# A change to a kernel

A Trainium2 kernel in raw Bass. Each change is traced through the code before it is run; then its result is given, and at the end why.

## The inputs

From the reference program:

~~~python
kernel_name = 'mk_macaron_d4_jaxref_r8_278f67'
~~~

The reference program's inputs, by name, type and shape:

~~~text
L0_attn_x: float32 [1, 2048, 128]
L0_attn_Wq: float32 [128, 1024]
L0_attn_Wk: float32 [128, 256]
L0_attn_Wv: float32 [128, 256]
L0_attn_Wconv: float32 [1536, 4]
L0_attn_Wa: float32 [128, 16]
L0_attn_Walpha: float32 [128, 16]
L0_attn_Wb: float32 [128, 4]
L0_attn_A_log: float32 [16]
L0_attn_dt_bias: float32 [16]
L0_attn_norm_w: float32 [64]
L0_attn_Wo: float32 [1024, 128]
L0_ffn_router_w: float32 [8, 128]
L0_ffn_router_b: float32 [8]
L0_ffn_expert_w: float32 [8, 128, 128]
L0_ffn_expert_b: float32 [8, 128]
L1_attn_W_in: float32 [128, 384]
L1_attn_b_in: float32 [384]
L1_attn_W_out: float32 [128, 128]
L1_attn_b_out: float32 [128]
L1_ffn_rw1: float32 [128, 128]
L1_ffn_rb1: float32 [128]
L1_ffn_rw2: float32 [128, 8]
L1_ffn_rb2: float32 [8]
L1_ffn_we1: float32 [8, 128, 512]
L1_ffn_be1: float32 [8, 512]
L1_ffn_we2: float32 [8, 512, 128]
L1_ffn_be2: float32 [8, 128]
L2_attn_guidance_trajectories: float32 [64, 128]
L2_ffn_router_gate: float32 [8, 128]
L2_ffn_w_gate: float32 [8, 512, 128]
L2_ffn_router_up: float32 [8, 128]
L2_ffn_w_up: float32 [8, 512, 128]
L2_ffn_router_down: float32 [8, 512]
L2_ffn_w_down: float32 [8, 128, 512]
L3_attn_a: float32 [128]
L3_attn_b: float32 [128]
L3_attn_w_out: float32 [128, 128]
L3_attn_b_out: float32 [128]
L3_ffn_router_w: float32 [128, 16]
L3_ffn_wg_r: float32 [16, 128, 32]
L3_ffn_wu_r: float32 [16, 128, 32]
L3_ffn_wd_r: float32 [16, 32, 128]
L3_ffn_wg_s: float32 [2, 128, 64]
L3_ffn_wu_s: float32 [2, 128, 64]
L3_ffn_wd_s: float32 [2, 64, 128]
~~~

## The kernel

This version passes the check below. Parts that the changes do not touch are left out, as marked.

~~~python
import numpy as np
import concourse.bass as bass
from concourse import mybir
from contextlib import ExitStack
F32 = mybir.dt.float32
BF16 = mybir.dt.bfloat16
ACT = mybir.ActivationFunctionType
ALU = mybir.AluOpType
AX = mybir.AxisListType
P = 128
D = 128
T = 2048
TB = 512
NB = T // TB
TPB = TB // P
# ... lines 16 to 18 left out
ROUTERS = 2
EXPERTS = 8
SLOT_TILES = 2 * TPB + EXPERTS - 1
# ... lines 22 to 25 left out
        self.sem, self.start = sem, LEAD
    def at(self, n):
        return n + (self.start + 1)
class Later:
    def __init__(self, counter, by):
        self.counter, self.by, self.sem = counter, by, counter.sem
    def at(self, n):
        return self.counter.at(n + self.by)
# ... lines 34 to 46 left out
        self.bank = [psum[:, b * TB:(b + 1) * TB] for b in range(8)]
# ... lines 48 to 506 left out
        at = (i * TPB + j) * ROUTERS + r
        return bass.IndirectOffsetOnAxis(ap=self.d.row[:, n, at:at + 1], axis=0)
    def pool_scatter(self, pool, n, first=0, end=4 * TPB, when=None):
        k, step = self.k, 0
        pool.wait_ge(self.placed.sem, self.placed.at(n))
        pool.wait_ge(self.tokens_out.sem, self.tokens_out.at(n))
        for step in range(first, end):
# ... lines 514 to 528 left out
        self.tiles, self.last, self.base = (t(n, [P, W]) for n in ("tiles", "last", "base"))
# ... lines 530 to 545 left out
        self.tiles, self.last, self.base = (t(n, [P, E]) for n in ("tiles", "last", "base"))
# ... lines 547 to 553 left out
        self.k, self.gather, self.mix, self.turn, self.add, self.added, self.passed = k, gather, mix, turn, add, added, passed
# ... lines 555 to 588 left out
        self.norm = Norm(k, st, self.xn, variance_bank=banks[0], later=norm_later, early=(stage in ("A1", "L1", "L2")),
                         centre_bank=centre_bank, copied_later=copied_later)
# ... lines 591 to 603 left out
    def pe(self, pe, step, n=0):
# ... lines 605 to 635 left out
    def act(self, act, step, n=0):
# ... lines 637 to 665 left out
    def dve(self, dve, step, n=0):
# ... lines 667 to 678 left out
class Opening:
# ... lines 680 to 688 left out
    def clear_slots(self, sp):
        k = self.k
        for rows in k.slot_rows + k.linear_rows[0] + k.linear_rows[1]:
            sp.dma_start(rows.rearrange("(t p) d -> p t d", p=P),
                         k.probs[:, 0:SLOT_TILES * D].rearrange("p (t d) -> p t d", d=D)).then_inc(k.stored, 16)
# ... lines 694 to 699 left out
    def dve(self, dve):
        k, left = self.k, self.expert_b
        dve.wait_ge(self.weights_here, 16)
        for part in range(3):
            dve.tensor_copy(k.expert_b_parts[:, part, :], left)
            dve.drain()
            if part < 2:
                dve.tensor_tensor(self.bias_rest[:, :], left, k.expert_b_parts[:, part, :], ALU.subtract)
                dve.drain()
                left = self.bias_rest[:, :]
# ... lines 710 to 719 left out
        for step in range(steps):
# ... lines 721 to 723 left out
        for step in range(steps):
# ... lines 725 to 727 left out
        for step in range(steps):
# ... lines 729 to 752 left out
def top1_ffn(k, w, loads=(), begun=False, follows=None, opening=None):
    nc, E = k.nc, 8
    with ExitStack() as s:
# ... lines 756 to 759 left out
        norm = Norm(k, st, xn, variance_bank=5)
        route = Route(k, st, "route", E, 1, 1, "all", rows, bias=w["router_b"])
        spread, scale, used = (k.counter(x) for x in ("spread", "scaled", "expert_used"))
        y_ready, x_done = k.counter("y_ready"), k.counter("x_done")
        spread_to = [k.bank[2], k.bank[3], k.bank[6]]
        bank_y = [k.bank[4], k.bank[7]]
        EXPERTS = NB * E
        block = s.enter_context(nc.Block())
        k.loads += len(loads)
        ahead = follows(k, st, later=NB, banks=(5,)) if follows else None
# ... lines 770 to 778 left out
        def _(pe):
# ... lines 780 to 808 left out
            def expert(n, e):
# ... lines 810 to 816 left out
                if e == 0 and n > 1:
                    pe.wait_ge(x_done.sem, x_done.at(n - 2))
# ... lines 819 to 875 left out
        def _(dve):
# ... lines 877 to 904 left out
            def add_to_x(n):
                dve.wait_ge(y_ready.sem, y_ready.at(n))
                xb = k.x[:, bass.ts(n, TB)]
                dve.scalar_tensor_tensor(xb, bank_y[n % 2], 0.5, xb, ALU.mult, ALU.add).then_inc(x_done.sem, 1)
# ... lines 909 to 919 left out
def sorted_silu_ffn(k, w, loads=(), begun=None, follows=None, leave=False):
    nc, C = k.nc, 4
    TILES, RING, LAST, AHEAD = SLOT_TILES, 6, NB * SLOT_TILES - 1, 2
    HIDDEN = (0, 3, 4)
    with ExitStack() as s:
# ... lines 925 to 933 left out
        norm = Norm(k, st, xn, early=True, centre_bank=5)
# ... lines 935 to 938 left out
        slots_turned, slots_out = k.counter("slots_turned"), k.counter("slots_out")
# ... lines 940 to 943 left out
        y_here, y_mixed, y_turned, x_done = (k.counter(x) for x in ("y_here", "y_mixed", "y_turned", "y_added"))
# ... lines 945 to 947 left out
        ahead = follows(k, st, later=NB, centre_bank=5, copied_later=NB, token_bank=5) if follows else None
# ... lines 949 to 959 left out
        def mix(dve, n):
            dve.wait_ge(y_here.sem, dma(y_here, 8 * (n + 1)))
            rows = y_back[:, :, :, :].rearrange("p i j d -> p (i j) d")
            share = d.share[:, n, :, :].rearrange("p i j -> p (i j)").unsqueeze(2).to_broadcast([P, 2 * TPB, D])
            dve.tensor_tensor(rows, rows, share, ALU.mult)
            dve.drain()
            dve.tensor_tensor(y_back[:, 0, :, :], y_back[:, 0, :, :], y_back[:, 1, :, :], ALU.add).then_inc(y_mixed.sem, 1)
        def turn_y(pe, n, bank):
            pe.wait_ge(y_mixed.sem, y_mixed.at(n))
            for j in range(TPB):
                mm = pe.transpose(bank[:, j * P:(j + 1) * P], y_back[:, 0, j, :], k.ident[:, :])
            mm.then_inc(y_turned.sem, 1)
        def add_to_x(dve, n, bank):
            xb = k.x[:, bass.ts(n, TB)]
            dve.wait_ge(y_turned.sem, y_turned.at(n))
            dve.scalar_tensor_tensor(xb, bank[:, :], 0.5, xb, ALU.mult, ALU.add).then_inc(x_done.sem, 1)
        @block.sync
        def _(sp):
            left = list(loads)
# ... lines 979 to 1027 left out
        def _(pool):
            def scatter(n, first, end):
                if n > 1 and first == 0:
                    for here in slots_here:
                        pool.wait_ge(here.sem, dma(here, n - 1))
                route.pool_scatter(pool, n, first, end)
# ... lines 1034 to 1052 left out
        def _(pe):
# ... lines 1054 to 1056 left out
            def prepare(n, step):
                if step == "centre":
                    pe.wait_ge(tok_out.sem, tok_out.at(n - 1))
                    norm.pe_centre(pe, n)
                elif step == "variance":
                    pe.wait_ge(route.placed.sem, route.placed.at(n - 1))
                    norm.pe_variance(pe, n)
                elif step == "spread":
                    norm.pe_spread(pe, n)
                elif step == "hidden":
                    pe.wait_ge(norm.normed.sem, norm.normed.at(n))
                    pe.matmul(k.bank[1][:, :], w["rw1"], xn[:, bass.ts(n, TB)], start=True, stop=True).then_inc(r_pre.sem, 1)
                elif step == "tokens":
                    turn_tokens(n)
                elif step == "logits":
                    pe.wait_ge(r_hid.sem, r_hid.at(n))
                    route.pe_logits(pe, w["rw2"], lambda j: router_hidden[:, j * P:(j + 1) * P])
                elif step == "by_token":
                    route.pe_by_token(pe, n)
                elif step == "rank":
                    route.pe_rank(pe, n)
            def turn_slots(n, group):
                g, a, b = groups[group]
                pe.wait_ge(slots_here[g].sem, dma(slots_here[g], n + 1))
                pe.wait_ge(slots_out.sem, slots_out.at(4 * n + g - 1))
                for t in range(a, b):
                    mm = pe.transpose(k.bank[2][:, (t - a) * P:(t - a + 1) * P], slots[:, t, :], k.ident[:, :])
                mm.then_inc(slots_turned.sem, 1)
            def first_layer(g):
# ... lines 1086 to 1090 left out
                if m % 4 == 0:
                    pe.wait_ge(slots_out.sem, slots_out.at(4 * n + m // 4))
# ... lines 1093 to 1107 left out
            def next_norm(n, step):
                if step == "centre":
                    pe.wait_ge(x_done.sem, x_done.at(n))
# ... lines 1111 to 1119 left out
            for n in range(NB):
                for m in range(TILES):
# ... lines 1122 to 1140 left out
                    elif m == 13 and n == NB - 1:
                        if ahead:
                            pe.wait_ge(ahead.norm.copied.sem, ahead.norm.copied.at(1))
                        pe.wait_ge(x_done.sem, x_done.at(NB - 3))
# ... lines 1145 to 1168 left out
        def _(act):
            def prepare(n, step):
                if step == "centre":
                    norm.act_square(act, n)
                elif step == "variance":
                    norm.act_deviation(act, n)
                elif step == "hidden":
                    act.wait_ge(r_pre.sem, r_pre.at(n))
                    act.activation(router_hidden[:, :], k.bank[1][:, :], ACT.Silu, bias=w["rb1"]).then_inc(r_hid.sem, 1)
                elif step == "tokens":
                    if n > 1:
                        act.wait_ge(put[n % 2].sem, dma(put[n % 2], 8 * (n // 2)))
                    route.act_tokens(act, n, k.bank[5])
                elif step == "logits":
                    route.act_logits_out(act, n)
                elif step == "second":
                    route.act_exp(act, n)
            def out_slots(n, group):
                g, a, b = groups[group]
                act.wait_ge(slots_turned.sem, slots_turned.at(4 * n + g))
                act.activation(turned[:, a:b, :].rearrange("p t c -> p (t c)"), k.bank[2][:, 0:(b - a) * P], ACT.Copy).then_inc(slots_out.sem, 1)
# ... lines 1190 to 1230 left out
        def _(dve):
            def prepare(n, step):
                if step == "invert":
                    norm.dve_invert(dve, n)
                elif step == "norm":
                    norm.dve_norm(dve, n)
                elif step == "first":
                    route.dve_first(dve, n)
                elif step == "second":
                    route.dve_second(dve, n)
# ... lines 1241 to 1294 left out
    k.passed({"router_pre": NB, "router_hidden": NB, "tokens_turned": NB, "tokens_out": NB, "slots_turned": 4 * NB,
              "slots_out": 4 * NB, "hidden_pre": NB * TILES, "hidden_done": NB * TILES * C, "y_ready": NB * TILES,
# ... lines 1297 to 1302 left out
    if leave:
        last = NB - 1
        return Leftover(k, lambda pool, first, end: gather(pool, last, first, end), lambda dve: mix(dve, last), lambda pe, bank: turn_y(pe, last, bank),
                        lambda dve, bank: add_to_x(dve, last, bank), x_done, mixed_passed)
    mixed_passed()
    return None
# ... lines 1309 to 1316 stand in the diff
        slots, ring, back = k.linear_slots, k.linear_out, k.linear_back
        turned = st("turned", [P, 2, 4, P])
        y = st("down_sum", [P, TPB, D])
        inter = k.probs[:, :].rearrange("p (b c t) -> p b c t", b=2, c=C)
        norm = Norm(k, st, xn, early=True, apart=True)
# ... lines 1322 to 1324 left out
        slots_turned, slots_out = k.counter("slots_turned"), k.counter("slots_out")
# ... lines 1326 to 1328 left out
        scaled, mixed, silu, product, inter_turned, inter_out = (
            k.counter("lin_" + x) for x in ("scaled", "mixed", "silu", "inter", "inter_turned", "inter_out"))
        down_made, down_used, y_turned, x_done = (k.counter(x) for x in ("lin_down_made", "lin_down_used", "lin_y_turned", "x_done"))
        block = s.enter_context(nc.Block())
        k.loads += len(loads)
        ahead = follows(k, st, later=0, banks=(7, 1), centre_bank=6, bank=7) if follows else None
        def dma(counter, n):
            return counter.start + 16 * n
        def group_of(n, r, g):
            return (n * ROUTERS + r) * 4 + g
        def group_after(n, m):
            r, t = divmod(m, SLOT_TILES)
            if t % 4 != 1:
                return None
            return (n, r, t // 4 + 1) if t // 4 < 3 else (n, 1, 0) if r == 0 else None
# ... lines 1344 to 1356 stand in the diff
                route.was_put(sp, r, n)
                if n > 0:
                    sp.wait_ge(slots_turned.sem, slots_turned.at(group_of(n - 1, r, 3)))
# ... lines 1360 to 1363 left out
            def store(n, m):
                i = n * TILES + m
                r, t = divmod(m, SLOT_TILES)
# ... lines 1367 to 1371 left out
            for r in range(ROUTERS):
                bring_slots(0, r)
            for n in range(NB):
# ... lines 1375 to 1381 left out
                if n + 1 < NB:
                    for r in range(1 if n == 0 else 0, ROUTERS):
# ... lines 1384 to 1390 left out
        def _(pool):
            def at_tile(n, m):
                pool.wait_ge(made.sem, made.at(n * TILES + m))
            def at_half(n, q):
                pool.wait_ge(down_made.sem, down_made.at(n * HALVES + q))
            def scatter(n, when):
                if n > 1:
                    for here in slots_here[0] + slots_here[1]:
                        pool.wait_ge(here.sem, dma(here, n - 1))
# ... lines 1400 to 1407 stand in the diff
                    if 4 * n + j > 1:
                        pool.wait_ge(inter_turned.sem, inter_turned.at(4 * n + j - 2))
# ... lines 1410 to 1414 left out
            late = begun.scattered < 4 * TPB
            if left:
                left.gather(pool, 0, TPB)
            route.pool_scatter(pool, 0, begun.scattered, 4 * TPB, lambda step: at_tile(0, step - begun.scattered))
# ... lines 1419 to 1428 stand in the diff
            experts = [[None] * SLOT_TILES for _ in range(ROUTERS)]
            def load_experts(n, r, a, b):
                pe.wait_ge(route.placed.sem, route.placed.at(n))
                pe.load(k.pe_tile_regs[r][a:b], d.tile_expert[0:1, n, r * 16 + a:r * 16 + b])
                experts[r][a:b] = [pe.snap(reg, min_val=0, max_val=EXPERTS - 1) for reg in k.pe_tile_regs[r][a:b]]
            def turn_slots(n, r, g):
                q = group_of(n, r, g)
# ... lines 1436 to 1441 stand in the diff
            def expand(n, m):
                i = n * TILES + m
                r, t = divmod(m, SLOT_TILES)
                q = group_of(n, r, t // 4)
                if t % 4 == 0:
# ... lines 1447 to 1453 stand in the diff
                    pe.wait_ge(left.added.sem, left.added.at(NB - 2))
                pe.matmul(k.bank[bank_of(n, m)][:, :], turned[:, q % 2, t % 4, :],
                          w["up" if r else "gate"][:, bass.ds(experts[r][t] * TB, TB)], start=True, stop=True).then_inc(made.sem, 1)
            def turn_inter(n, j):
# ... lines 1458 to 1465 stand in the diff
                    mm = pe.transpose(k.bank[0][:, c * P:(c + 1) * P], back[:, j % 2, 0, c * P:(c + 1) * P], k.ident[:, :])
# ... lines 1467 to 1480 stand in the diff
                        norm.pe_centre(pe, 2)
# ... lines 1482 to 1488 stand in the diff
                    return
                if step == 0:
                    pe.wait_ge(norm.normed.sem, norm.normed.at(n))
                    route.pe_logits(pe, w["router_gate_up"], lambda j: xn[:, n * TB + j * P:n * TB + (j + 1) * P])
                elif step == 1:
                    route.pe_by_token(pe, n)
                elif step == 2:
# ... lines 1496 to 1518 stand in the diff
                if step:
# ... lines 1520 to 1527 left out
            def down(n, q):
# ... lines 1529 to 1544 stand in the diff
                if n == NB - 2 and ahead:
                    pe.wait_ge(ahead.second.normed.sem, ahead.second.normed.at(1))
                    pe.wait_ge(ahead.route.rows_ready.sem, ahead.route.rows_ready.at(0))
                pe.wait_ge(inter_out.sem, inter_out.at(4 * n + 3))
# ... lines 1549 to 1551 left out
                down_route.pe_logits(pe, *((w["router_down"][:, c, :], lambda j, c=c: inter[:, n % 2, c, j * P:(j + 1) * P])
                                           for c in range(C)))
            load_experts(0, 0, 0, SLOT_TILES)
            for step in range(3):
                route_block(1, step)
            turn_slots(0, 0, 0)
            for kind, n in PHASES:
# ... lines 1559 to 1574 stand in the diff
                            turn_inter(*turn_at[m])
                        if ahead and n == NB - 1:
                            host(m)
                else:
                    for q in range(HALVES):
# ... lines 1580 to 1593 stand in the diff
            def out_slots(n, r, g):
                q = group_of(n, r, g)
                act.wait_ge(slots_turned.sem, slots_turned.at(q))
                act.activation(turned[:, q % 2, 0:tiles_in(g), :].rearrange("p t c -> p (t c)"), k.bank[2][:, 0:tiles_in(g) * P],
                               ACT.Copy).then_inc(slots_out.sem, 1)
            def evict(n, m):
# ... lines 1600 to 1603 left out
                act.activation(ring[:, i % RING, :], k.bank[bank_of(n, m)][:, :], ACT.Copy).then_inc(evicted.sem, 1)
            def scale_gate(n, j):
                act.wait_ge(gathered[j % 2].sem, dma(gathered[j % 2], 4 * (2 * n + j // 2 + 1)))
                act.activation(back[:, j % 2, 0, :], back[:, j % 2, 0, :], ACT.Copy,
                               scale=d.share[:, n, 0, j * ROUTERS:j * ROUTERS + 1]).then_inc(scaled.sem, 1)
# ... lines 1609 to 1611 left out
            def out_inter(n, j):
                act.wait_ge(inter_turned.sem, inter_turned.at(4 * n + j))
# ... lines 1614 to 1622 stand in the diff
                    elif m == 8:
                        norm.act_deviation(act, 2)
            def route_block(n, step):
                if n == NB:
                    return
                if step == 0:
                    route.act_logits_out(act, n)
                elif step == 2:
                    if n > 1:
# ... lines 1632 to 1638 stand in the diff
                if step:
                    ahead.act(act, step)
                if m == 14:
                    ahead.second.act_square(act, 1)
                elif m == 16:
                    ahead.second.act_deviation(act, 1)
            for step in range(3):
                route_block(1, step)
            out_slots(0, 0, 0)
            for kind, n in PHASES:
                if kind == "expand":
                    if n == 1:
                        out_slots(1, 0, 0)
                    mix_at = mixing(n)
                    for m in range(TILES):
# ... lines 1654 to 1656 left out
                        prepare(n, m)
                        if m in mix_at:
# ... lines 1659 to 1666 stand in the diff
                    for q in range(HALVES):
                        if q == 3:
                            down_route.act_logits_out(act, n)
# ... lines 1670 to 1677 stand in the diff
        @block.vector
        def _(dve):
            def mix(n, j):
                gate, gate_second, up, up_second = (back[:, j % 2, i, :] for i in range(4))
                share = lambda i, r: d.share[:, n, i, j * ROUTERS + r:j * ROUTERS + r + 1]
                dve.wait_ge(gathered[j % 2].sem, dma(gathered[j % 2], 4 * (2 * n + j // 2 + 1)))
                dve.tensor_scalar(up, up, share(0, 1), None, ALU.mult)
                dve.wait_ge(scaled.sem, scaled.at(4 * n + j))
                dve.scalar_tensor_tensor(gate, gate_second, share(1, 0), gate, ALU.mult, ALU.add).then_inc(mixed.sem, 1)
                dve.drain()
                dve.scalar_tensor_tensor(up, up_second, share(1, 1), up, ALU.mult, ALU.add)
                dve.drain()
            def multiply(n, j):
                dve.wait_ge(silu.sem, silu.at(4 * n + j))
# ... lines 1692 to 1698 stand in the diff
                for e in range(4):
                    share = down_route.comb[:, j, 4 * half + e:4 * half + e + 1]
                    here = from_bank[:, e * D:(e + 1) * D]
                    dve.drain()
                    if half == 0 and e == 0:
                        last = dve.tensor_scalar(y[:, j, :], here, share, None, ALU.mult)
                    else:
                        last = dve.scalar_tensor_tensor(y[:, j, :], here, share, y[:, j, :], ALU.mult, ALU.add)
                last.then_inc(down_used.sem, 1)
            def add_to_x(n):
                xb = k.x[:, bass.ts(n, TB)]
                dve.wait_ge(y_turned.sem, y_turned.at(n))
# ... lines 1711 to 1738 stand in the diff
                if step:
                    ahead.dve(dve, step)
# ... lines 1741 to 1744 left out
            route.dve_choose(dve, 1)
            for kind, n in PHASES:
# ... lines 1747 to 1767 stand in the diff
                        if q == 3:
                            for earlier in range(q):
                                use_down(n, earlier)
                        if q > 2:
                            use_down(n, q)
            add_to_x(NB - 1)
# ... lines 1774 to 1776 left out
    if left:
        left.passed()
# ... lines 1779 to 1784 left out
    k.passed({"slots_turned": 4 * ROUTERS * NB, "slots_out": 4 * ROUTERS * NB, "lin_made": NB * TILES, "lin_evicted": NB * TILES,
              "lin_y_turned": NB, "x_done": NB, "lin_down_made": NB * HALVES, "lin_down_used": NB * HALVES})
    k.passed({"lin_" + x: 4 * NB for x in ("scaled", "mixed", "silu", "inter", "inter_turned", "inter_out")})
def shared_routed_ffn(k, w, loads=(), begun=None, follows=None):
    nc, C = k.nc, 4
    C1 = C + 1
    with ExitStack() as s:
# ... lines 1792 to 1797 left out
        norm = Norm(k, st, xn, variance_bank=7)
# ... lines 1799 to 1802 left out
        gate_scaled, used, x_done = k.counter("scaled"), k.counter("expert_used"), k.counter("x_done")
# ... lines 1804 to 1807 left out
        ahead = follows(k, st, later=0, banks=(7,)) if follows else None
# ... lines 1809 to 1812 left out
        def routed(i, step, last=NB - 1):
# ... lines 1814 to 1828 left out
        def _(pe):
# ... lines 1830 to 1843 left out
            def down(i):
                n, c = i // C1, i % C1
                pe.wait_ge(inter_ready.sem, inter_ready.at(i))
                if c == 0:
                    pe.wait_ge(x_done.sem, x_done.at(n - 1))
# ... lines 1849 to 1917 left out
        def _(dve):
# ... lines 1919 to 1928 left out
            def add_to_x(n):
                dve.wait_ge(used.sem, used.at(n * C1 + C))
                xb = k.x[:, n * TB:(n + 1) * TB]
                dve.scalar_tensor_tensor(xb, bank_y[:, :], 0.5, xb, ALU.mult, ALU.add).then_inc(x_done.sem, 1)
# ... lines 1933 to 1956 left out
def scan_attention(k, w, follows):
    nc = k.nc
    with ExitStack() as s:
# ... lines 1960 to 1963 left out
        norm = Norm(k, st, driven, variance_bank=5)
        tanh_done, scanned = k.counter("scan_input"), k.counter("scanned")
        y_ready, x_done = k.counter("y_ready"), k.counter("x_done")
        block = s.enter_context(nc.Block())
        ahead = follows(k, st, later=0, banks=(7, 7), centre_bank=3)
# ... lines 1969 to 1972 left out
        def _(pe):
            def project(n):
                pe.wait_ge(scanned.sem, scanned.at(n))
                pe.wait_ge(x_done.sem, x_done.at(n - 2))
# ... lines 1977 to 1983 left out
            pe.wait_ge(x_done.sem, x_done.at(0))
# ... lines 1985 to 2009 left out
        def _(dve):
# ... lines 2011 to 2015 left out
            def add_to_x(n):
                dve.wait_ge(y_ready.sem, y_ready.at(n))
                xb = k.x[:, n * TB:(n + 1) * TB]
                dve.scalar_tensor_tensor(xb, k.bank[2 + n % 2 * 4][:, :], w["b_out"], xb, ALU.add,
                                         ALU.add).then_inc(x_done.sem, 1)
# ... lines 2021 to 2040 left out
def window_attention(k, w, follows=None):
    nc, G, NT = k.nc, 64, T // P
    V = P + G
    with ExitStack() as s:
# ... lines 2045 to 2066 left out
        ahead = follows(k, junk_st, later=0, norm_later=0, banks=(7, 7), centre_bank=6, bank=7, token_bank=6)
# ... lines 2068 to 2070 left out
        def two_banks(b, at=0):
# ... lines 2072 to 2074 left out
        def of(t, b):
# ... lines 2076 to 2166 left out
        def _(act):
# ... lines 2168 to 2170 left out
            def deviate(b):
# ... lines 2172 to 2176 left out
                act.activation(of(rstd, b), of(var, b), ACT.Sqrt, scale=1.0 / D, bias=k.ln_eps[:, :]).then_inc(deviation.sem, 1)
            def magnitude(b):
# ... lines 2179 to 2183 left out
                act.activation(of(mag, b), of(mag_sq, b), ACT.Sqrt).then_inc(mag_ready.sem, 1)
            def exponentials(b):
                for t in range(TPB):
                    i = tile(b, t)
                    last = act.activation(parts[:, i, P:V], parts[:, i, P:V], ACT.Exp, scale=along[:, i:i + 1],
                                          accum_out=total[:, i:i + 1])
                last.then_inc(exped.sem, 1)
            def mix(b):
                act.wait_ge(sum_ready.sem, sum_ready.at(b))
                for t in range(TPB):
                    i = tile(b, t)
                    last = act.activation(mixed[:, i, :], two_banks(b)[:, t, 0:V], ACT.Copy, scale=wsum[:, i:i + 1])
                last.then_inc(mixed_ready.sem, 1)
# ... lines 2197 to 2225 left out
        def _(dve):
# ... lines 2227 to 2238 left out
            def normalise(b):
# ... lines 2240 to 2243 left out
                for t in range(TPB):
                    i = tile(b, t)
                    last = dve.tensor_scalar(xn[:, i, :], two_banks(b)[:, t, 0:V], rstd[:, i:i + 1], None, ALU.mult)
                last.then_inc(xn_ready.sem, 1)
# ... lines 2248 to 2250 left out
            def values(b):
# ... lines 2252 to 2259 left out
                for t in range(TPB):
                    i = tile(b, t)
                    last = dve.tensor_scalar(parts[:, i, P:V], parts[:, i, P:V], blend[:, i:i + 1], None, ALU.mult)
                last.then_inc(values_ready.sem, 1)
            def invert_sums(b):
# ... lines 2265 to 2267 left out
                dve.reciprocal(of(wsum, b), of(wsum, b)).then_inc(sum_ready.sem, 1)
            def add_to_x(b):
                dve.wait_ge(out_ready.sem, out_ready.at(b))
                xb = k.x[:, b * TB:(b + 1) * TB]
                dve.tensor_tensor(xb, k.bank[4][:, :], xb, ALU.add).then_inc(done.sem, 1)
# ... lines 2273 to 2316 left out
def softmax_attention(k, w, scratch, follows=None):
    nc = k.nc
    HEADS, HD, GH = 16, 8, 4
# ... lines 2320 to 2329 left out
    with ExitStack() as s:
# ... lines 2331 to 2342 left out
        norm = Norm(k, early, xn, early=True)
# ... lines 2344 to 2375 left out
        ahead = follows(k, Carve(k.big_low[:, 0:8 * TB]), later=0, banks=(1, 6), apart=6, token_bank=0, copied_later=NB) if follows else None
# ... lines 2377 to 2382 left out
        with nc.Block() as block:
# ... lines 2384 to 2472 left out
            def _(pool):
# ... lines 2474 to 2482 left out
                def split_max(i):
# ... lines 2484 to 2486 left out
                    left = neg_max[:, :]
                    for part in range(3):
                        pool.tensor_copy(max_parts[:, part * n:(part + 1) * n], left)
                        pool.drain()
                        if part < 2:
                            pool.tensor_tensor(max_rest[:, :], left, max_parts[:, part * n:(part + 1) * n], ALU.subtract)
                            pool.drain()
                            left = max_rest[:, :]
                    pool.drain().then_inc(max_split.sem, 1)
                def values(g):
# ... lines 2497 to 2499 left out
                    for half in range(2):
                        at = slice(half * KT // 2, (half + 1) * KT // 2)
                        last = pool.tensor_tensor(v_group[g % 2][:, at, :, 0:HD],
                                                  v_all[half][:, :, g * 32:(g + 1) * 32].rearrange("p t (h d) -> p t h d", d=HD),
                                                  bias.unsqueeze(1).to_broadcast([P, KT // 2, GH, HD]), ALU.add)
                    last.then_inc(v_ready.sem, 1)
# ... lines 2506 to 2538 left out
            def _(pe):
                def item(n, which):
# ... lines 2541 to 2551 left out
                    into = k.bank[2 + at % 4]
                    tokens = xn[:, n * TB:(n + 1) * TB]
                    if which < 2:
                        pe.matmul(into[:, :], w["row_k" if which == 0 else "row_q"], tokens, start=True, stop=True).then_inc(row_pre.sem, 1)
                    elif which < 4:
                        pe.matmul(into[:, :], w["qk"][:, which - 2, :], tokens, start=True, stop=True).then_inc(pre.sem, 1)
# ... lines 2558 to 2645 left out
                for i in range(STEPS):
                    for m in range(TILES_OF):
# ... lines 2648 to 2654 left out
                        if h == 2:
                            if kt == PROJECT_AT + 1 and more:
                                if i > 0:
                                    pe.wait_ge(x_done.sem, x_done.at(i - 1))
# ... lines 2659 to 2755 left out
            def _(dve):
# ... lines 2757 to 2761 left out
                def row_highest(m):
                    i, hp, qt, kb = pair_at(m)
                    dve.wait_ge(row_scores.sem, row_scores.at(m))
                    into = highest[:, i % 2, :, kb:kb + 1].rearrange("p (h q) o -> p h (q o)", q=TPB)[:, 2 * hp:2 * hp + 2, qt:qt + 1]
                    dve.tensor_reduce(into, k.row_pair[hp].rearrange("p (h t) -> p h t", h=2), AX.X, ALU.max).then_inc(row_max.sem, 1)
# ... lines 2767 to 2781 left out
                def add_to_x(i):
                    dve.wait_ge(y_ready.sem, y_ready.at(i))
                    xb = k.x[:, i % QB * TB:(i % QB + 1) * TB]
                    if i // QB < GROUPS - 1:
                        last = dve.tensor_tensor(xb, k.bank[7][:, :], xb, ALU.add)
                    else:
                        last = dve.scalar_tensor_tensor(xb, k.bank[7][:, :], w["out_bias"], xb, ALU.add, ALU.add)
                    last.then_inc(x_done.sem, 1)
# ... lines 2790 to 2836 left out
class GateTables:
# ... lines 2838 to 2910 left out
    def sp_keep(self, sp, i):
        sp.wait_ge(self.dve_step.sem, self.dve_step.at(3 * i + 2))
        for rows, t in zip(self.by_head, (self.since, self.steps)):
            sp.dma_start(rows[self.of(i), :, :].rearrange("c h t -> (c h) t"), t[:, i, :]).then_inc(self.rows_kept.sem, 16)
# ... lines 2915 to 2919 left out
class ChunkTiles:
    def __init__(self, k, scratch, by_head):
        G, R, HD, PAIRS = 4, 4, 64, 2
# ... lines 2923 to 2969 left out
    TILES, KTILE = 12, 8
    st = Carve(k.big_high[:, 0:TAPS_AT])
    ring = [st(f"xn{b}", [P, 3 + TB]) for b in range(2)]
    norm = Norm(k, st, None, ring=[xn[:, 3:] for xn in ring])
# ... lines 2974 to 3162 left out
def run_chunks(k, w, tables, tiles, follows):
    nc = k.nc
    G, R, HD, PAIRS = 4, 4, 64, 2
# ... lines 3166 to 3175 left out
     o_turned, oT_ready, y_ready, x_done) = (k.counter(n) for n in names)
# ... lines 3177 to 3191 left out
        ahead = follows(k, local, later=0, norm_later=0, banks=(7, 1), centre_bank=6, bank=4)
        ahead.second.bank0 = k.bank[0]
# ... lines 3194 to 3529 left out
            def add_to_x(c):
                dve.wait_ge(y_ready.sem, y_ready.at(c))
                xb = k.x[:, bass.ts(c, CH)]
                dve.tensor_tensor(xb, k.bank[7][:, 0:CH], xb, ALU.add).then_inc(x_done.sem, 1)
# ... lines 3534 to 3645 left out
            "before": np.triu(np.full((P, P), 1 / P, f), 1), "tile_no": np.tile(np.arange(16, dtype=f)[None], (P, 1)),
# ... lines 3647 to 3726 left out
    where, at = {}, 0
# ... lines 3728 to 3739 left out
        step = -(-cols // pieces) if cols > pieces * P else cols
# ... lines 3741 to 3748 left out
def build(nc, dram, where, x_in, x_out, stages=STAGES):
    with ExitStack() as stack:
# ... lines 3751 to 3778 left out
        k.centre, k.mean, k.ident, k.ln_eps, k.before, k.tile_no = (
            piece("const", n) for n in ("centre", "mean", "ident", "ln_eps", "before", "tile_no"))
# ... lines 3781 to 3808 left out
        here, weights_here, x_here, select_here = (stack.enter_context(nc.semaphore(n)) for n in (
# ... lines 3810 to 3914 left out
~~~

## The check

Each version is built for the chip and then run in the instruction-level simulator with its race detector on. The run must end, and the outputs must be finite and agree with the reference within bounds. A version can fail by a data race, a semaphore race, a deadlock, NaN or inf, wrong values, a read of memory that it has not written, or a refusal by the build. The simulator fills memory that was never written with NaN and refuses most reads of bytes that still belong to an earlier tile. The race detector takes semaphore waits and drains, with what follows from them, as order. Queue order serves between TensorE's matmuls and transposes, except in the row-tile case below; on another engine it does not order a compute instruction's write after an earlier compute instruction's read, whatever the distance. It also counts as data races, when nothing orders them, two engines on one PSUM bank and 32-partition quadrant, reads included; two matmuls from different row tiles of one tiling mode into one bank and quadrant; and two Pool instructions in which different Q7 cores both read or both write the same 16 partitions, the cores being counted from each operand's start partition. A wait on an engine's compute instruction covers its earlier compute instructions. Most reads of SBUF or PSUM bytes last written under another tensor's name are refused, padding included.

## Change 1, to the kernel above

~~~diff
--- before.py
+++ after.py
@@ -1309,8 +1309,9 @@
 def sorted_linear_ffn(k, w, loads=(), begun=None, follows=None, left=None):
     nc, C, HALVES, RING = k.nc, 4, 2 * TPB, 6
     TILES = ROUTERS * SLOT_TILES
+    ROUTE_AT, RANK_STEP = (-3, 0, 15, 0), (5, 5, 5, 7)
     PHASES = (("expand", 0), ("expand", 1), ("down", 0), ("expand", 2), ("down", 1), ("expand", 3), ("down", 2), ("down", 3))
-    BANKS = 5
+    BANKS, DOWN_BANKS, TURN_AFTER = 5, ((2, 3, 4, 5, 6, 7, 3, 4), (2, 5, 6, 7, 3, 4, 2, 5)), 5
     with ExitStack() as s:
         st = lambda name, shape, dt=F32: s.enter_context(nc.sbuf_tensor(k.fresh(name), shape, dt))
         xn, d = k.xn, k.linear_desk
@@ -1344,13 +1345,19 @@
         def tiles_in(g):
             return min(4, SLOT_TILES - 4 * g)
         def mixing(n):
-            return {12: (n - 1, 0), 17: (n - 1, 1), 25: (n - 1, 2)} if n > 0 else {}
+            at = {0: (), NB - 2: (14, 20, 27)}.get(n, (10, 18, 26))
+            return {m: (n - 1, j) for j, m in enumerate(at)}
         def mixing_down(n):
-            last = {3: (NB - 1, 0), 4: (NB - 1, 1), 6: (NB - 1, 2)} if n == NB - 2 else {}
-            return {1: (n, TPB - 1), **last}
+            last = {NB - 2: {2: (NB - 1, 0), 5: (NB - 1, 1)}, NB - 1: {0: (NB - 1, 2)}}
+            return {**last.get(n, {}), 1: (n, TPB - 1)}
+        def turning(n):
+            late = [mixing(n + 1)[m] for m in mixing(n + 1) if m + TURN_AFTER >= TILES] if n + 1 < NB else []
+            return {**{q + 1: of for q, of in mixing_down(n).items()}, **{0: of for of in late}}
         def bank_of(n, m):
-            return 3 + m % (3 if ahead and n == NB - 1 else BANKS)
-        last_half = lambda bank: max(q for q in range(HALVES) if 3 + q % BANKS == bank)
+            return 3 + (m + 2) % (3 if ahead and n == NB - 1 else BANKS)
+        def down_bank(n, q):
+            return DOWN_BANKS[n == NB - 1][q]
+        last_half = lambda n, bank: max(q for q in range(HALVES) if down_bank(n, q) == bank)
         @block.sync
         def _(sp):
             def bring_slots(n, r):
@@ -1400,8 +1407,8 @@
                 route.pool_scatter(pool, n, 0, 4 * TPB, when)
             def gather(n, when):
                 step = 0
-                for j, r in ((0, 0), (1, 0), (0, 1), (1, 1), (2, 0), (2, 1), (3, 0), (3, 1)):
-                    if j < 2:
+                for j, r in ((j, r) for j in range(TPB) for r in range(ROUTERS)):
+                    if j == 0:
                         for i in range(RING):
                             upto = [t for t in range(SLOT_TILES * (r + 1)) if t % RING == i]
                             pool.wait_ge(stored[i].sem, dma(stored[i], n * TILES // RING + len(upto)))
@@ -1419,10 +1426,11 @@
             scatter(1, lambda step: at_tile(0, 8 + step * 4 // 3 if late else 4 + step * 8 // 5))
             for n in range(1, NB):
                 gather(n - 1, lambda step: at_tile(n, min(2 * step, TILES - 1)))
-                if n + 1 < NB:
-                    scatter(n + 1, lambda step: at_half(n - 1, step // 2 - 1) if step > 1 else None)
                 if left and n == 1:
                     left.gather(pool, TPB, 2 * TPB)
+                    scatter(n + 1, lambda step: at_half(n - 1, step * 3 // 8))
+                elif n + 1 < NB:
+                    scatter(n + 1, lambda step: at_half(n - 1, step // 2 - 1) if step > 1 else None)
             gather(NB - 1, lambda step: at_half(NB - 2, step // 2 - 1) if step > 1 else None)
         @block.tensor
         def _(pe):
@@ -1436,6 +1444,8 @@
                 pe.wait_ge(slots_here[r][g].sem, dma(slots_here[r][g], n + 1))
                 if q > 0:
                     pe.wait_ge(slots_out.sem, slots_out.at(q - 1))
+                if n > 1 and (r, g) == (0, 0):
+                    pe.wait_ge(down_used.sem, down_used.at((n - 2) * HALVES))
                 for t in range(tiles_in(g)):
                     mm = pe.transpose(k.bank[2][:, t * P:(t + 1) * P], slots[:, r, 4 * g + t, :], k.ident[:, :])
                 mm.then_inc(slots_turned.sem, 1)
@@ -1447,7 +1457,7 @@
                     pe.wait_ge(slots_out.sem, slots_out.at(q))
                 width = 3 if ahead and n == NB - 1 else BANKS
                 if m < BANKS and n > 1:
-                    pe.wait_ge(down_used.sem, down_used.at((n - 2) * HALVES + last_half(bank_of(n, m))))
+                    pe.wait_ge(down_used.sem, down_used.at((n - 2) * HALVES + last_half(n - 2, bank_of(n, m))))
                 if n == 1 or m >= width:
                     pe.wait_ge(evicted.sem, evicted.at(i - width))
                 if left and i == 2:
@@ -1458,8 +1468,8 @@
                 pe.wait_ge(product.sem, product.at(4 * n + j))
                 if j == 0 and n < 2:
                     pe.wait_ge(route.tokens_out.sem, route.tokens_out.at(n + 2))
-                elif (n, j) in ((2, 0), (NB - 1, TPB - 1)):
-                    pe.wait_ge(x_done.sem, x_done.at(1 if n == 2 else 2))
+                elif (n, j) == (2, 0):
+                    pe.wait_ge(x_done.sem, x_done.at(1))
                 else:
                     pe.wait_ge(inter_out.sem, inter_out.at(4 * n + j - 1))
                 for c in range(C):
@@ -1467,14 +1477,16 @@
                 mm.then_inc(inter_turned.sem, 1)
             def turn_y(n):
                 pe.wait_ge(down_used.sem, down_used.at(n * HALVES + HALVES - 1))
-                pe.wait_ge(inter_out.sem, inter_out.at((3, 7, 14, 15)[n]))
+                pe.wait_ge(inter_out.sem, inter_out.at((3, 7, 15, 15)[n]))
+                if n == NB - 1:
+                    pe.wait_ge(x_done.sem, x_done.at(n - 1))
                 for j in range(TPB):
                     mm = pe.transpose(k.bank[0][:, j * P:(j + 1) * P], y[:, j, :], k.ident[:, :])
                 mm.then_inc(y_turned.sem, 1)
             def prepare(n, m):
                 if n == 2:
                     last_norm(m)
-                route_block(n + 1, m - (-3 if n == 0 else 11 if n == 2 else 0))
+                route_block(n + 1, m - ROUTE_AT[n])
                 if n == 0:
                     if m == 6:
                         pe.wait_ge(route.tokens_out.sem, route.tokens_out.at(1))
@@ -1482,7 +1494,7 @@
                     elif m == 8:
                         pe.wait_ge(route.placed.sem, route.placed.at(1))
                         norm.pe_variance(pe, 2)
-                    elif m == 10:
+                    elif m == 12:
                         norm.pe_spread(pe, 2)
             def route_block(n, step):
                 if n == NB:
@@ -1496,23 +1508,23 @@
                     if n > 1:
                         pe.wait_ge(norm.copied.sem, norm.copied.at(n))
                     route.pe_tokens(pe, n, k.bank[0], xn)
-                elif step == 5:
+                elif step == RANK_STEP[n]:
                     route.pe_rank(pe, n)
             def last_norm(m):
-                if m == 1:
-                    turn_y(0)
-                elif left and m == 3:
+                if left and m == 1:
                     pe.wait_ge(down_route.shifted.sem, down_route.shifted.at(0))
                     left.turn(pe, k.bank[1])
-                elif m == 5:
+                elif m == 6:
+                    turn_y(0)
+                elif m == 8:
                     if left:
                         left.wait(pe)
                     pe.wait_ge(x_done.sem, x_done.at(0))
                     norm.pe_centre(pe, 3)
-                elif m == 7:
+                elif m == 10:
                     pe.wait_ge(down_route.shifted.sem, down_route.shifted.at(0))
                     norm.pe_variance(pe, 3)
-                elif m == 9:
+                elif m == 13:
                     norm.pe_spread(pe, 3)
             def host(m):
                 step = {5: "centre", 8: "variance", 11: "spread", 15: "logits", 17: "by_token", 24: "turn"}.get(m)
@@ -1529,16 +1541,20 @@
                 j, half = divmod(q, 2)
                 if half == 0:
                     pe.wait_ge(inter_out.sem, inter_out.at(4 * n + j))
-                if q >= BANKS:
-                    pe.wait_ge(down_used.sem, down_used.at(n * HALVES + q - BANKS))
+                bank = down_bank(n, q)
+                mine = [earlier for earlier in range(q) if down_bank(n, earlier) == bank]
+                if mine:
+                    pe.wait_ge(down_used.sem, down_used.at(n * HALVES + mine[-1]))
                 elif n == NB - 1:
-                    pe.wait_ge(down_used.sem, down_used.at((n - 1) * HALVES + last_half(3 + q)))
+                    pe.wait_ge(down_used.sem, down_used.at((n - 1) * HALVES + last_half(n - 1, bank)))
+                elif bank == 2:
+                    pe.wait_ge(slots_out.sem, slots_out.at(group_of(n + 1, 1, 3)))
                 else:
-                    into = [m for m in range(TILES) if bank_of(n + 1, m) == 3 + q]
+                    into = [m for m in range(TILES) if bank_of(n + 1, m) == bank]
                     if into:
                         pe.wait_ge(evicted.sem, evicted.at((n + 1) * TILES + into[-1]))
                 for c in range(C):
-                    mm = pe.matmul(k.bank[3 + q % BANKS][:, :], inter[:, n % 2, c, j * P:(j + 1) * P],
+                    mm = pe.matmul(k.bank[bank][:, :], inter[:, n % 2, c, j * P:(j + 1) * P],
                                    w["down"][:, c, half * TB:(half + 1) * TB], start=(c == 0), stop=(c == C - 1))
                 mm.then_inc(down_made.sem, 1)
             def down_logits(n):
@@ -1559,16 +1575,16 @@
                 if kind == "expand":
                     if n == 1:
                         turn_slots(1, 0, 0)
-                    turn_at = {m + 3: of for m, of in mixing(n).items()}
+                    turn_at = {m + TURN_AFTER: of for m, of in mixing(n).items()}
                     for m in range(TILES):
-                        if m in (3, 7, 11):
-                            load_experts(n, 1, (m - 3) // 4 * 5, (m - 3) // 4 * 5 + 5)
-                        elif m in (20, 24, 28) and n + 1 < NB:
-                            load_experts(n + 1, 0, (m - 20) // 4 * 5, (m - 20) // 4 * 5 + 5)
+                        if m < SLOT_TILES and m % 2 == 0:
+                            load_experts(n, 1, m, min(m + 2, SLOT_TILES))
+                        elif n == 0 and m >= SLOT_TILES and m % 2:
+                            load_experts(1, 0, m - SLOT_TILES, min(m - SLOT_TILES + 2, SLOT_TILES))
                         if group_after(n, m):
                             turn_slots(*group_after(n, m))
                         expand(n, m)
-                        if n == 3 and m == 2:
+                        if n == 3 and m == 6:
                             turn_y(1)
                         prepare(n, m)
                         if m in turn_at:
@@ -1580,14 +1596,16 @@
                         if q == 3:
                             down_logits(n)
                         down(n, q)
+                        if n + 2 < NB and q < 5:
+                            load_experts(n + 2, 0, 3 * q, 3 * q + 3)
+                        if n + 2 < NB and q == 6:
+                            turn_slots(n + 2, 0, 0)
                         if q == 3:
                             down_route.pe_by_token(pe, n)
-                        elif q == 0 and n == NB - 1:
-                            turn_y(n - 1)
-                        if q == 6 and n + 2 < NB:
-                            turn_slots(n + 2, 0, 0)
-                        if q - 1 in mixing_down(n):
-                            turn_inter(*mixing_down(n)[q - 1])
+                            if n == NB - 1:
+                                turn_y(n - 1)
+                        if q in turning(n):
+                            turn_inter(*turning(n)[q])
             turn_y(NB - 1)
         @block.scalar
         def _(act):
@@ -1614,9 +1632,9 @@
                 act.activation(inter[:, n % 2, :, j * P:(j + 1) * P], k.bank[0][:, :].rearrange("p (c t) -> p c t", c=C),
                                ACT.Copy).then_inc(inter_out.sem, 1)
             def prepare(n, m):
-                if n == 2 and m in (5, 7):
-                    (norm.act_square if m == 5 else norm.act_deviation)(act, 3)
-                route_block(n + 1, m - (-3 if n == 0 else 11 if n == 2 else 0))
+                if n == 2 and m in (8, 10):
+                    (norm.act_square if m == 8 else norm.act_deviation)(act, 3)
+                route_block(n + 1, m - ROUTE_AT[n])
                 if n == 0:
                     if m == 6:
                         norm.act_square(act, 2)
@@ -1632,7 +1650,7 @@
                         for r in range(ROUTERS):
                             route.was_put(act, r, n - 2)
                     route.act_tokens(act, n, k.bank[0])
-                elif step == 3:
+                elif step == RANK_STEP[n] - 2:
                     route.act_exp(act, n)
             def host(m):
                 step = {5: "square", 8: "deviation", 15: "logits", 19: "exp", 24: "rows"}.get(m)
@@ -1659,8 +1677,8 @@
                             scale_gate(*mix_at[m])
                         if m - 1 in mix_at:
                             silu_gate(*mix_at[m - 1])
-                        if m - 3 in mix_at:
-                            out_inter(*mix_at[m - 3])
+                        if m - TURN_AFTER in mix_at:
+                            out_inter(*mix_at[m - TURN_AFTER])
                         if ahead and n == NB - 1:
                             host(m)
                 else:
@@ -1670,8 +1688,8 @@
                             down_route.act_exp(act, n)
                         if q == 6 and n + 2 < NB:
                             out_slots(n + 2, 0, 0)
-                        if q - 1 in mixing_down(n):
-                            out_inter(*mixing_down(n)[q - 1])
+                        if q in turning(n):
+                            out_inter(*turning(n)[q])
                         if q in mixing_down(n):
                             scale_gate(*mixing_down(n)[q])
                             silu_gate(*mixing_down(n)[q])
@@ -1692,7 +1710,7 @@
                 dve.tensor_tensor(back[:, j % 2, 0, :], back[:, j % 2, 0, :], back[:, j % 2, 2, :], ALU.mult).then_inc(product.sem, 1)
             def use_down(n, q):
                 j, half = divmod(q, 2)
-                from_bank = k.bank[3 + q % BANKS]
+                from_bank = k.bank[down_bank(n, q)]
                 dve.wait_ge(down_made.sem, down_made.at(n * HALVES + q))
                 if q == 0 and n > 0:
                     dve.wait_ge(y_turned.sem, y_turned.at(n - 1))
@@ -1711,28 +1729,26 @@
                 dve.scalar_tensor_tensor(xb, k.bank[0][:, :], 0.5, xb, ALU.mult, ALU.add).then_inc(x_done.sem, 1)
             def prepare(n, m):
                 if n == 2:
-                    if m == 1:
+                    if left and m == 1:
+                        left.add(dve, k.bank[1])
+                    elif m == 6:
                         add_to_x(0)
-                    elif left and m == 2:
-                        left.mix(dve)
-                    elif left and m == 4:
-                        left.add(dve, k.bank[1])
-                    elif m == 7:
+                    elif m == 10:
                         norm.dve_invert(dve, 3)
-                    elif m == 9:
+                    elif m == 13:
                         norm.dve_norm(dve, 3)
-                step = m - (-3 if n == 0 else 11 if n == 2 else 0)
+                step = m - ROUTE_AT[n]
                 if n + 1 < NB:
                     if step == 1:
                         route.dve_choose(dve, n + 1)
-                    elif step == 4:
+                    elif step == RANK_STEP[n + 1] - 1:
                         route.dve_weigh(dve, n + 1)
-                    elif step == 5:
+                    elif step == RANK_STEP[n + 1]:
                         route.dve_place(dve, n + 1)
                 if n == 0:
                     if m == 8:
                         norm.dve_invert(dve, 2)
-                    elif m == 10:
+                    elif m == 12:
                         norm.dve_norm(dve, 2)
             def host(m):
                 step = {9: "invert", 12: "norm", 18: "choose", 20: "weigh"}.get(m)
@@ -1747,21 +1763,23 @@
                 if kind == "expand":
                     mix_at = mixing(n)
                     for m in range(TILES):
-                        prepare(n, m)
-                        if n == 3 and m == 2:
-                            add_to_x(1)
                         if m in mix_at:
                             mix(*mix_at[m])
                         if m - 2 in mix_at:
                             multiply(*mix_at[m - 2])
+                        prepare(n, m)
+                        if n == 3 and m == 6:
+                            add_to_x(1)
                         if ahead and n == NB - 1:
                             host(m)
                 else:
                     for q in range(HALVES):
-                        if n == NB - 1 and q == 1:
-                            add_to_x(n - 1)
+                        if left and n == 0 and q == 2:
+                            left.mix(dve)
                         if q == 3:
                             down_route.dve_weights(dve, n)
+                            if n == NB - 1:
+                                add_to_x(n - 1)
                         if q in mixing_down(n):
                             mix(*mixing_down(n)[q])
                             multiply(*mixing_down(n)[q])
~~~

### Trace

1. Hunks in order.
- Constants: ROUTE_AT, RANK_STEP, DOWN_BANKS, TURN_AFTER.
- `mixing`, `mixing_down`, new `turning`; `bank_of` rotated by 2; `down_bank`, `last_half`.
- Pool: gather order j-outer, stored waits only at j == 0; `left.gather` before scatter(2).
- PE: bank 2 guard in `turn_slots`; `expand` wait by the new `last_half`; `turn_inter`/`turn_y` waits on bank 0; norm, rank and left steps moved; `down` banks and guards; expert loads in small pieces; turns by `turning`.
- ACT: norm steps, exp, `out_inter` moved.
- DVE: `left.mix` into down 0, `left.add` at m = 1, add_to_x moved, mix before prepare.

2. Schedule numbers. TILES = 30, HALVES = 8. mixing(1) and mixing(3) sit at 10, 18, 26; mixing(2) at 14, 20, 27. With TURN_AFTER = 5, turns in expand fall at 15, 23 (19, 25 for n = 2). The third is late (31 or 32 >= 30), so turning(0) = {2:(0,3), 0:(0,2)}, turning(1) likewise, turning(2) = {0:(2,2), 2:(2,3), 3:(3,0), 6:(3,1)}, turning(3) = {1:(3,2), 2:(3,3)}. Each (n,j) is turned once and in counter order. The last multiply is at m = 28 or 29, inside the loop. `down(n, 4)` needs inter_out 4n+2, turned at q = 0 (q = 1 for n = 3); `down_logits` at q = 3 needs 4n+3, turned at q = 2. ACT and DVE use the same tables, so the counts agree.

3. Could the pool deadlock? gather(n-1) has 16 steps. j = 0 ends at step 3, tile 6, before mix at 10. j = 2 waits inter_turned(4(n-1)), a turn at m = 15 or 19, and ends at tile 22, before 26 or 27. gather(3): j = 1 waits (2,3), turned at q = 2, and half 2, before mix at q = 5; j = 3 waits (3,1), turned at q = 6, and half 6, before mix in down 3. scatter(2) with left waits halves up to 15*3//8 = 5; without it, up to 6. `turn_slots(n + 2, 0, 0)` comes after down(n, 6), so the pool is never behind PE's own wait. The stored waits at (0,0) and (0,1) precede the reads of each router's rows. Closed.

4. Bank 2. down(0,0) waits slots_out of group (1,1,3), the last group in expand 1. turn_slots(2,0,0) waits `down_used.at((n - 2) * HALVES)`, that is use_down(0,0). In down 3, q = 0 waits half 0 of down 2 and q = 6 waits its own half 0. Closed.

5. Banks 3 to 7 after down 0. last_half for 5, 6, 7, 3, 4 is 3, 4, 5, 6, 7. Expand 2 tiles 0 to 4 use 5, 6, 7, 3, 4 and wait those. Expand 3 has width 3: tiles 0, 1, 2 use 5, 3, 4 and wait halves 3, 6, 7, so all of down 1 is read before the host starts at m = 5. down(2,4) and down(2,5), banks 6 and 7, come after the waits on `ahead.second.normed` and `rows_ready` in `down_logits` at q = 3. Down 3's banks 5, 6, 7, 3, 4 wait halves 3 to 7 of down 2. Closed.

6. Bank 0 and y. turn_y(0) at m = 6 follows inter_out 3; centre(3) waits x_done(0); turn (1,0) waits tokens_out(3), produced at m = 17. turn (2,0) waits x_done(1), added at m = 6. turn (3,3) waits inter_out 14; turn_y(2) follows with inter_out 15, and turn_y(3) waits x_done(2). use_down(3,0) waits y_turned(2), issued at q = 3. dve_weights(3) now precedes add_to_x(2), but `dve.drain()` inside mix(3,2) orders it after use_down(2,7)'s reads of comb. Closed.

7. Bank 1 and the leftover. left.turn at m = 1 waits shifted(0), and expand(2,0) has already waited down_used(0,3), later than dve_weights(0). left.mix at down 0, q = 2 needs the second left.gather, now straight after gather(0). Variance follows left.wait at m = 8. Closed.

8. Expert registers. Router 1 loads 0-1, 2-3, ..., 14 at even m up to 14, all before m = 15; block 1's router 0 at odd m from 15 to 29; blocks 2 and 3 in down 0 and down 1, three per half for five halves. No register is reloaded before its last matmul. RANK_STEP[4] is not reached: PE and ACT return at n == NB, and DVE tests n + 1 < NB. Closed.

9. First trips of expand, block 0. Before: bank_of(0,0..4) = 3, 4, 5, 6, 7. After: 3 + (m + 2) % 5 = 5, 6, 7, 3, 4. For n = 0 and m < 5 neither the down_used nor the evicted wait is issued. The one remaining line, directly before the matmul, is `if left and i == 2: pe.wait_ge(left.added.sem, left.added.at(NB - 2))`. It stood before the write of bank 5; it now stands before bank 7, while bank 5 is written at i = 0. Is bank 5 what it guarded? In `sorted_silu_ffn` the centre and token bank of the follower is 5. In its last block PE waits `ahead.norm.copied.at(1)` and x_done(NB - 3) at m == 13, the guards needed before turning y of block 2 into bank 5. DVE's add_to_x(NB - 2) then reads that bank and increments exactly this counter. The call that names the bank is left out, but the waits fit bank 5.

10. Does an earlier PE wait cover the add? Before expand(0,0) PE waits placed(0), normed(1), logits_out(1), and slots_here and slots_out for group 0. placed(0) and normed(1) are DVE work hosted in the previous stage; whether they follow its add_to_x(2) is in lines left out, and what the end of a Block orders is not printed. If normed(1) comes after the add it covers the read. The explicit wait placed between tiles 1 and 2 suggests that they do not cover it. Within the printed lines nothing orders the DVE read of bank 5 before the matmul of tile 0. The Trainium skill's PSUM page makes a TensorE write beside a VectorE read of one bank and quadrant a collision.

11. Weighing. The schedule, counters, bank 2, bank 0 and registers close. The exposed place is bank 5 at i = 0, whose guard stayed at i == 2 when `bank_of` was rotated. It is met at the first tile of the linear stage. The forecast is a data race on PSUM bank 5, with real doubt because an unseen DVE order could cover it.

Verdict before the run: it fails with a data race (chance of passing: 42 in 100).

### Result

The version passed the check. It also gave the right result on a Trainium2 chip.

## Why change 1 passed

A near version deadlocked:

~~~text
DeadlockException: Deadlock detected!
simulate(): machine quiescent with 13 timeline(s) still parked — deadlock:
  Core 0: PE waits for SP, SP waits for PL, PL waits for PE.
  The program has branches, so an instruction said to be still to come may never run.
  Core 0: PE is stuck at I-24952 (EventSemaphore, just before kernel.py:1450): gka_z_out_or_slots_here_0 (Sem205) is 168 and must be >= 184. SP I-23261 (DMACopy, kernel.py:1369) would add 16, but comes 1 instruction after I-23260, where SP is stuck; 5 more instructions would add to it.
  Core 0: SP is stuck at I-23260 (EventSemaphore, 
~~~

From that version to this one (the hunks that bear on the fault; 3 others are left out):

~~~diff
--- before.py
+++ after.py
@@ -1312,5 +1312,5 @@
     ROUTE_AT, RANK_STEP = (-3, 0, 15, 0), (5, 5, 5, 7)
     PHASES = (("expand", 0), ("expand", 1), ("down", 0), ("expand", 2), ("down", 1), ("expand", 3), ("down", 2), ("down", 3))
-    BANKS, DOWN_BANKS, TURN_AFTER = 5, (3, 4, 5, 6, 7, 2), 5
+    BANKS, DOWN_BANKS, TURN_AFTER = 5, ((2, 3, 4, 5, 6, 7, 3, 4), (2, 5, 6, 7, 3, 4, 2, 5)), 5
     with ExitStack() as s:
         st = lambda name, shape, dt=F32: s.enter_context(nc.sbuf_tensor(k.fresh(name), shape, dt))
@@ -1357,5 +1357,5 @@
             return 3 + (m + 2) % (3 if ahead and n == NB - 1 else BANKS)
         def down_bank(n, q):
-            return DOWN_BANKS[(q + (2 if n == NB - 1 else 0)) % len(DOWN_BANKS)]
+            return DOWN_BANKS[n == NB - 1][q]
         last_half = lambda n, bank: max(q for q in range(HALVES) if down_bank(n, q) == bank)
         @block.sync
@@ -1445,6 +1445,6 @@
                 if q > 0:
                     pe.wait_ge(slots_out.sem, slots_out.at(q - 1))
-                if n > 1 and (r, g) == (0, 1):
-                    pe.wait_ge(down_used.sem, down_used.at((n - 2) * HALVES + last_half(n - 2, 2)))
+                if n > 1 and (r, g) == (0, 0):
+                    pe.wait_ge(down_used.sem, down_used.at((n - 2) * HALVES))
                 for t in range(tiles_in(g)):
                     mm = pe.transpose(k.bank[2][:, t * P:(t + 1) * P], slots[:, r, 4 * g + t, :], k.ident[:, :])
@@ -1541,10 +1543,11 @@
                     pe.wait_ge(inter_out.sem, inter_out.at(4 * n + j))
                 bank = down_bank(n, q)
-                if q >= len(DOWN_BANKS):
-                    pe.wait_ge(down_used.sem, down_used.at(n * HALVES + q - len(DOWN_BANKS)))
+                mine = [earlier for earlier in range(q) if down_bank(n, earlier) == bank]
+                if mine:
+                    pe.wait_ge(down_used.sem, down_used.at(n * HALVES + mine[-1]))
                 elif n == NB - 1:
                     pe.wait_ge(down_used.sem, down_used.at((n - 1) * HALVES + last_half(n - 1, bank)))
                 elif bank == 2:
-                    pe.wait_ge(slots_out.sem, slots_out.at(group_of(n + 2, 0, 0) if n + 2 < NB else group_of(NB - 1, 1, 3)))
+                    pe.wait_ge(slots_out.sem, slots_out.at(group_of(n + 1, 1, 3)))
                 else:
                     into = [m for m in range(TILES) if bank_of(n + 1, m) == bank]
@@ -1596,10 +1599,10 @@
                         if n + 2 < NB and q < 5:
                             load_experts(n + 2, 0, 3 * q, 3 * q + 3)
-                        if n + 2 < NB and q == 1:
+                        if n + 2 < NB and q == 6:
                             turn_slots(n + 2, 0, 0)
                         if q == 3:
                             down_route.pe_by_token(pe, n)
-                        elif q == 0 and n == NB - 1:
-                            turn_y(n - 1)
+                            if n == NB - 1:
+                                turn_y(n - 1)
                         if q in turning(n):
                             turn_inter(*turning(n)[q])
@@ -1684,5 +1687,5 @@
                             down_route.act_logits_out(act, n)
                             down_route.act_exp(act, n)
-                        if q == 1 and n + 2 < NB:
+                        if q == 6 and n + 2 < NB:
                             out_slots(n + 2, 0, 0)
                         if q in turning(n):
~~~

The most breakable place is the first slot group of block n + 2, turned inside `down`. PE's `turn_slots(n + 2, 0, 0)` waits for `slots_here`. SP fills that after Pool's scatter of the block, and the scatter waits on `down_made`. With `left`, `scatter(n + 1, lambda step: at_half(n - 1, step * 3 // 8))` reaches half 5 at step 14. The other form, `step // 2 - 1`, reaches half 6.

PE makes those halves itself, so it must issue half 6 before it blocks. `if n + 2 < NB and q == 6:` stands after `down(n, q)` and does so.

The near version turned at `q == 1`, when halves 2 and later were still behind PE's own wait. Its message gives that cycle: PE waits for SP, SP for Pool, Pool for PE, with `slots_here_0` at 168 and 184 needed, one block's 16 short. The message, printed only in part, does not name Pool's instruction in that part; `at_half` is the likely wait. The code and the message decide the case.

The bank 2 lines had to move with it. `DOWN_BANKS` now gives halves 0 to 7 of an ordinary `down` one bank 2 use, at q = 0. That half waits `slots_out.at(group_of(n + 1, 1, 3))`, and the turn waits `down_used.at((n - 2) * HALVES)`. The kernel before the change also turned at q = 6.

The trace in hindsight. The forecast was wrong. Steps 9 and 10 carried it. Step 9 recounts correctly: `bank_of(0, 0)` moved from 3 to 5, while `if left and i == 2` now precedes bank 7. Step 10 then took "nothing orders the DVE read of bank 5" from the position of that wait, saying it "suggests that they do not cover it". A wait placed at the old first use of bank 5 shows where it was enough, not that earlier waits fall short.

Before `expand(0, 0)`, `load_experts` waits `route.placed` and `route_block(1, 0)` waits `norm.normed.at(1)`. By the check's rule, a wait on an engine's compute instruction covers its earlier compute instructions. These were candidates that step 10 named and then set aside. The pass shows that the checker found no unordered access there; which wait orders it was not shown, and the lines that name the read's bank are left out.

Step 3 closed the real risk correctly: the turn comes after `down(n, 6)`, and the scatter needs half 6 at most. The counts in steps 4, 5 and 8 also hold.

To carry over. When a turn that needs a Pool scatter moves inside PE's loop, take the largest half the scatter waits for and check that PE issues it before it blocks. When bank numbering rotates past an explicit guard, list the earlier waits that may cover the bank before calling the guard's old place necessary.
